# Routed experts: order of the two residual subtractions on VectorE, and a new semaphore for the packed third group of the down projection

A Trainium2 kernel in raw Bass, reviewed for correctness before it was run.

## The reference

~~~python
import numpy as np
import jax
import jax.numpy as jnp
def _softmax(x, axis=-1):
    return jax.nn.softmax(x, axis=axis)
def _gelu(x):
    return jax.nn.gelu(x, approximate=True)
def _silu(x):
    return jax.nn.silu(x)
def _sigmoid(x):
    return jax.nn.sigmoid(x)
def _layernorm(x, axis=-1, eps=1e-05):
    m = jnp.mean(x, axis=axis, keepdims=True)
    v = jnp.var(x, axis=axis, keepdims=True)
    return (x - m) / jnp.sqrt(v + eps)
def _scatter_add(tgt, idx, src, axis=0):
    return tgt.at[idx].add(src)
def _segment_sum(src, seg, n):
    return jax.ops.segment_sum(src, seg, n)
kernel_name = 'mk_recurrent_d1_jaxref_r2_116360'
def setup_inputs(seed: int=0):
    np.random.seed(seed)
    _w = jnp.asarray
    def _L0_attn_setup():
        import jax, jax.numpy as jnp
        import numpy as np
        def log_g(x):
            return jnp.where(x >= 0, jnp.log(jax.nn.relu(x) + 0.5), -jax.nn.softplus(-x))
        def _reference_tuple_inner(x, W1, b1, W2, b2, init_h):
            B, S, _ = x.shape
            Din = init_h.shape[0]
            proj = x @ W1 + b1
            hidden, forget_gate, input_gate = jnp.split(proj, 3, axis=-1)
            diff = jax.nn.softplus(-forget_gate) - jax.nn.softplus(-input_gate)
            log_coeffs = -jax.nn.softplus(diff)
            log_val_coeffs = -jax.nn.softplus(-diff)
            log_values = log_val_coeffs + log_g(hidden)
            prev_log_hidden = jnp.broadcast_to(log_g(init_h), (B, 1, Din))
            log_values = jnp.concatenate([prev_log_hidden, log_values], axis=1)
            log_coeffs = jnp.pad(log_coeffs, ((0, 0), (1, 0), (0, 0)))
            a_star = jnp.cumsum(log_coeffs, axis=1)
            log_h = a_star + jax.lax.cumlogsumexp(log_values - a_star, axis=1)
            out_h = jnp.exp(log_h[:, -S:])
            next_hidden = out_h[:, -1:]
            next_log_hidden = log_h[:, -1:]
            out = out_h @ W2 + b2
            return (out, next_hidden, next_log_hidden)
        key = jax.random.key(seed)
        ks = jax.random.split(key, 6)
        B, S, D, Din = (4, 2048, 512, 1024)
        x = jax.random.normal(ks[0], (B, S, D), jnp.float32)
        s1 = 1.0 / np.sqrt(D)
        W1 = jax.random.normal(ks[1], (D, 3 * Din), jnp.float32) * s1
        b1 = jax.random.normal(ks[2], (3 * Din,), jnp.float32) * s1
        b1 = b1.at[Din:2 * Din].add(1.0)
        s2 = 1.0 / np.sqrt(Din)
        W2 = jax.random.normal(ks[3], (Din, D), jnp.float32) * s2
        b2 = jax.random.normal(ks[4], (D,), jnp.float32) * s2
        init_h = jax.random.normal(ks[5], (Din,), jnp.float32)
        return {'x': x, 'W1': W1, 'b1': b1, 'W2': W2, 'b2': b2, 'init_h': init_h}
    _L0_attn_in = _L0_attn_setup()
    def _L0_ffn_setup():
        import jax, jax.numpy as jnp
        import numpy as np
        H = 512
        I = 1024
        E = 32
        B, S = (4, 1024)
        def _grouped_mm(a, w, group_sizes):
            return jax.lax.ragged_dot(a, w, group_sizes)
        def _swiglu(x, gw, uw, dw):
            return jax.nn.silu(x @ gw) * (x @ uw) @ dw
        key = jax.random.key(seed)
        ks = jax.random.split(key, 8)
        scale = 0.02
        inp = {'hidden_states': jax.random.normal(ks[0], (B, S, H), dtype=jnp.float32), 'gate_w': jax.random.normal(ks[1], (H, E), dtype=jnp.float32) * scale, 'shared_gate_w': jax.random.normal(ks[2], (H, I), dtype=jnp.float32) * scale, 'shared_up_w': jax.random.normal(ks[3], (H, I), dtype=jnp.float32) * scale, 'shared_down_w': jax.random.normal(ks[4], (I, H), dtype=jnp.float32) * scale, 'routed_gate_w': jax.random.normal(ks[5], (E, H, I), dtype=jnp.float32) * scale, 'routed_up_w': jax.random.normal(ks[6], (E, H, I), dtype=jnp.float32) * scale, 'routed_down_w': jax.random.normal(ks[7], (E, I, H), dtype=jnp.float32) * scale}
        return inp
    _L0_ffn_in = _L0_ffn_setup()
    _d = {'L0_attn_x': _L0_attn_in['x'], 'L0_attn_W1': _L0_attn_in['W1'], 'L0_attn_b1': _L0_attn_in['b1'], 'L0_attn_W2': _L0_attn_in['W2'], 'L0_attn_b2': _L0_attn_in['b2'], 'L0_attn_init_h': _L0_attn_in['init_h'], 'L0_ffn_gate_w': _L0_ffn_in['gate_w'], 'L0_ffn_shared_gate_w': _L0_ffn_in['shared_gate_w'], 'L0_ffn_shared_up_w': _L0_ffn_in['shared_up_w'], 'L0_ffn_shared_down_w': _L0_ffn_in['shared_down_w'], 'L0_ffn_routed_gate_w': _L0_ffn_in['routed_gate_w'], 'L0_ffn_routed_up_w': _L0_ffn_in['routed_up_w'], 'L0_ffn_routed_down_w': _L0_ffn_in['routed_down_w']}
    _x0 = _d['L0_attn_x']
    _d['L0_attn_x'] = jax.random.normal(jax.random.fold_in(jax.random.key(seed), 1), (8, 1024, 512), dtype=_x0.dtype)
    del _x0
    return _d
def reference(L0_attn_x, L0_attn_W1, L0_attn_b1, L0_attn_W2, L0_attn_b2, L0_attn_init_h, L0_ffn_gate_w, L0_ffn_shared_gate_w, L0_ffn_shared_up_w, L0_ffn_shared_down_w, L0_ffn_routed_gate_w, L0_ffn_routed_up_w, L0_ffn_routed_down_w):
    def _L0_attn_ref(x, W1, b1, W2, b2, init_h):
        import jax, jax.numpy as jnp
        import numpy as np
        def log_g(x):
            return jnp.where(x >= 0, jnp.log(jax.nn.relu(x) + 0.5), -jax.nn.softplus(-x))
        def _reference_tuple_inner(x, W1, b1, W2, b2, init_h):
            B, S, _ = x.shape
            Din = init_h.shape[0]
            proj = x @ W1 + b1
            hidden, forget_gate, input_gate = jnp.split(proj, 3, axis=-1)
            diff = jax.nn.softplus(-forget_gate) - jax.nn.softplus(-input_gate)
            log_coeffs = -jax.nn.softplus(diff)
            log_val_coeffs = -jax.nn.softplus(-diff)
            log_values = log_val_coeffs + log_g(hidden)
            prev_log_hidden = jnp.broadcast_to(log_g(init_h), (B, 1, Din))
            log_values = jnp.concatenate([prev_log_hidden, log_values], axis=1)
            log_coeffs = jnp.pad(log_coeffs, ((0, 0), (1, 0), (0, 0)))
            a_star = jnp.cumsum(log_coeffs, axis=1)
            log_h = a_star + jax.lax.cumlogsumexp(log_values - a_star, axis=1)
            out_h = jnp.exp(log_h[:, -S:])
            next_hidden = out_h[:, -1:]
            next_log_hidden = log_h[:, -1:]
            out = out_h @ W2 + b2
            return (out, next_hidden, next_log_hidden)
        return _reference_tuple_inner(x, W1, b1, W2, b2, init_h)[0]
    def _L0_ffn_ref(hidden_states, gate_w, shared_gate_w, shared_up_w, shared_down_w, routed_gate_w, routed_up_w, routed_down_w):
        import jax, jax.numpy as jnp
        import numpy as np
        H = 512
        I = 1024
        E = 32
        B, S = (4, 1024)
        def _grouped_mm(a, w, group_sizes):
            return jax.lax.ragged_dot(a, w, group_sizes)
        def _swiglu(x, gw, uw, dw):
            return jax.nn.silu(x @ gw) * (x @ uw) @ dw
        b, s, h = hidden_states.shape
        x = hidden_states.reshape(-1, h)
        shared_out = _swiglu(x, shared_gate_w, shared_up_w, shared_down_w)
        logits = x @ gate_w
        topk_ids = jnp.argmax(logits, axis=-1)
        topk_val = jnp.max(logits, axis=-1)
        scores = jax.nn.sigmoid(topk_val)[:, None]
        xs = x * scores
        tokens_per_expert = jnp.zeros((E,), jnp.int32).at[topk_ids].add(1)
        order = jnp.argsort(topk_ids)
        sorted_x = xs[order]
        g = _grouped_mm(sorted_x, routed_gate_w, tokens_per_expert)
        u = _grouped_mm(sorted_x, routed_up_w, tokens_per_expert)
        d = _grouped_mm(jax.nn.silu(g) * u, routed_down_w, tokens_per_expert)
        inv = jnp.argsort(order)
        routed_out = d[inv]
        return (shared_out + routed_out).reshape(b, s, h)
    x = L0_attn_x
    xn = _layernorm(x, axis=-1)
    s = _L0_attn_ref(xn, L0_attn_W1, L0_attn_b1, L0_attn_W2, L0_attn_b2, L0_attn_init_h)
    g = _silu(_L0_ffn_ref(xn, L0_ffn_gate_w, L0_ffn_shared_gate_w, L0_ffn_shared_up_w, L0_ffn_shared_down_w, L0_ffn_routed_gate_w, L0_ffn_routed_up_w, L0_ffn_routed_down_w))
    x = x + s * g
    return x
_drawn_inputs = setup_inputs
def setup_inputs(seed=0):
    import zlib
    import numpy as np
    out = dict(_drawn_inputs(seed))
    spreads = {}
    factors = {'L0_attn_W1': 4.117,
     'L0_attn_b1': 8.0,
     'L0_attn_b2': 8.0,
     'L0_attn_init_h': 8.0,
     'L0_ffn_gate_w': 3.762,
     'L0_ffn_routed_gate_w': 3.751,
     'L0_ffn_routed_up_w': 3.713,
     'L0_ffn_routed_down_w': 3.707,
     'L0_ffn_shared_gate_w': 3.348,
     'L0_ffn_shared_up_w': 3.277,
     'L0_ffn_shared_down_w': 3.277}
    for name, (base, spread) in spreads.items():
        noise = np.random.default_rng([zlib.crc32(name.encode()), seed]).standard_normal(out[name].shape)
        drawn = base * np.exp(spread * noise) if base else spread * noise
        out[name] = jnp.asarray(drawn.astype(out[name].dtype))
    for name, factor in factors.items():
        out[name] = (out[name] * factor).astype(out[name].dtype)
    return out
~~~

## The kernel before

This version failed with a data race:

~~~text
RaceCondition: Single-core race (core 0)
READ(thT_4356) without proper synchronization with prior op WRITE(thT_4356) which is DVE instruction #2004, but this READ is only synchronized with DVE instructions through #2003.
Prior Instruction I-9208 : DVE TensorTensor out=[dt.float32r@thT_4356_set+320:[[6144, 128], [1, 64]]] in=[dt.float32@th0_4348_set+256:[[384, 128], [1, 64]], dt.float32r@thT_4356_set+256:[[6144, 128], [1, 64]]] op=AluOpType.subtract 
Current Instruction I-9210 : DVE TensorTensor out=[dt.float32r@thT_4356_set+3072:[[6144, 128], [1, 384]]] in=[dt.float32@th0_4348_set:[[384, 128], [1, 384]], dt.float32r@thT_4356_set:[[6144, 128], [1, 384]]] op=AluOpType.subtract  update:S[thlo]++1
~~~

Parts that the change does not touch are left out, as marked.

~~~python
from contextlib import ExitStack
import concourse.bass as bass
from concourse import mybir
ALU = mybir.AluOpType
ACT = mybir.ActivationFunctionType
F32 = mybir.dt.float32
F32R = mybir.dt.float32r
BF16 = mybir.dt.bfloat16
I32 = mybir.dt.int32
U32 = mybir.dt.uint32
AX_X = mybir.AxisListType.X
P = 128
CHUNK = 512
TILES = CHUNK // P
EPS = 1e-5
UNIT = 32
PIECE = 384
SIZES = (8, 10, 12)
class Shapes:
    def __init__(self, x, W1, gate_w, sgw):
        self.B, self.S, self.D = x.shape
        self.T = self.B * self.S
# ... lines 23 to 33 left out
class Kit:
# ... lines 35 to 41 left out
    def sb(self, name, shape, dt=F32):
        return self.ctx.enter_context(self.nc.sbuf_tensor(name, shape, dt))
    def ps(self, name, shape, dt=F32):
        return self.ctx.enter_context(self.nc.psum_tensor(name, shape, dt))
    def sem(self, name):
        self.sems.append(self.nc.alloc_semaphore(name))
# ... lines 48 to 50 left out
def matmul_pairs(pe, out, w, x, start, stop):
    pe.matmul(out, w[0], x[0], start=start, stop=False)
    pe.matmul(out, w[0], x[1], start=False, stop=False)
    return pe.matmul(out, w[1], x[0], start=False, stop=stop)
def round_hi(act, hi, raw, done):
    act.activation(hi, raw, ACT.Copy).then_inc(done, 1)
def leave_lo(eng, lo, raw, hi, done):
    eng.tensor_tensor(lo, raw, hi, ALU.subtract).then_inc(done, 1)
def at_least(eng, sem, value):
    if not isinstance(value, int) or value > 0:
        eng.wait_ge(sem, value)
FIRST_PIECE, FIRST_UNIT, FIRST_THIRD, FULL, LAST = range(5)
def shared_sweep(nc, z, x, gate_w, sgw, suw, sdw, xT, xT_dram, xs_dram, ss_dram, onehot, ident, tok_dram,
                 slot, token, plan, b1, b1s, init_h, i0):
    NT, T = z.NT, z.T
    N = NT * z.E
    KD, NI, E, D, I, NCH = z.KD, z.NI, z.E, z.D, z.I, z.NCH
# ... lines 68 to 70 left out
    with ExitStack() as ctx:
# ... lines 72 to 75 left out
        QC = I // TILES
# ... lines 77 to 79 left out
        HALF = TILES // 2
# ... lines 81 to 114 left out
        TB = CHUNK // E
# ... lines 116 to 293 left out
        def _(pool):
# ... lines 295 to 301 left out
            def prep(c, j, it):
# ... lines 303 to 307 left out
                pool.wait_ge(newton, c * 5 + 2)
                pool.tensor_tensor(half[:], vrr[:], r0[:], ALU.mult).then_inc(newton, 1)
                pool.wait_ge(newton, c * 5 + 3)
                settle(pool, settled)
                pool.tensor_scalar(vr[:], half[:], -0.5, 1.5, ALU.mult, ALU.add).then_inc(newton, 1)
                pool.wait_ge(newton, c * 5 + 4)
                at_least(pool, xn_done, (c - 1) * TILES)
                at_least(pool, rs_done, c - 1)
                pool.tensor_tensor(rstd[:, j], vr[:], r0[:], ALU.mult).then_inc(newton, 1)
            def scale(c, j, it):
# ... lines 318 to 324 left out
                for q in range(TILES):
                    pool.tensor_scalar(x_in[:, j, q], x_in[:, j, q], mv[:, j, q, 0:1], rs[:, q:q + 1],
                                       ALU.subtract, ALU.mult).then_inc(xs_done, 1)
            def one(c, j, it, more, more2):
                if more2:
# ... lines 330 to 344 left out
        def _(act):
# ... lines 346 to 370 left out
            def h_hi(c, b):
                act.wait_ge(h_done, c * NI + b + 1)
                if b == 0:
                    at_least(act, y_mm, c * TILES)
                act.activation(hT[:, 0, b], h[:, b % 2], ACT.Copy).then_inc(hhi_done, 1)
            def one(c, j, it, more, more2):
                for b in range(NI):
# ... lines 378 to 391 left out
                for q in range(TILES):
                    act.wait_ge(y_mm, c * TILES + q + 1)
                    at_least(act, y_stored[q % 2], (c * (TILES // 2) + q // 2) * 16)
                    act.activation(y[:, q % 2], psY[q % 2][:], ACT.Copy).then_inc(y_copied, 1)
# ... lines 396 to 408 left out
        def _(dve):
# ... lines 410 to 429 left out
            def normalise(c, j, it):
# ... lines 431 to 435 left out
                for q in range(TILES):
                    if late(c):
                        dve.tensor_scalar(xn[:, q].rearrange("p (a k i) -> p a k i", a=KD, k=KD),
                                          by_quarter(x_in[:, j, q]), mv[:, j, q, 0:1], rstd[:, j, q:q + 1],
                                          ALU.subtract, ALU.mult).then_inc(xn_done, 1)
                        continue
                    dve.tensor_scalar(xn[:, q], x_in[:, j, q], mv[:, j, q, 0:1], rstd[:, j, q:q + 1],
                                      ALU.subtract, ALU.mult).then_inc(xn_done, 1)
            def turn(c, j, it, q):
                dve.wait_ge(quarters_loaded[q // HALF], (c - 1) * 16 * KD * KD)
                dve.transpose(xn[:, q], xq[:, q % HALF]).then_inc(quarters_turned, 1)
            def x_lo(c, j, it, q):
                dve.wait_ge(xhi_done, c * TILES + q + 1)
                sl = slice(q * P, (q + 1) * P)
                if late(c):
                    dve.tensor_tensor(by_block(xT[j][:, 1, :, sl]), turned_quarters(q), by_block(xT[j][:, 0, :, sl]),
                                      ALU.subtract).then_inc(xlo_done, 1)
                    return
                dve.tensor_tensor(xT[j][:, 1, :, sl], turned(c, q), xT[j][:, 0, :, sl], ALU.subtract)\
# ... lines 455 to 486 left out
            def h_lo(c, b):
                dve.wait_ge(hhi_done, c * NI + b + 1)
                dve.tensor_tensor(hT[:, 1, b], h[:, b % 2], hT[:, 0, b], ALU.subtract).then_inc(hlo_done, 1)
            steps = [0]
            def link(ins):
# ... lines 492 to 604 left out
        def _(pe):
# ... lines 606 to 643 left out
            def one(c, j, it, more, more2):
                first = isinstance(c, int) and c == 0
                for b in range(NI):
                    cols = slice(b * P, (b + 1) * P)
                    for m, bank, done, freed in ((0, psG[b % 2], g_mm, sg_done), (1, psU[b % 2], u_mm, h_done)):
# ... lines 649 to 651 left out
                        for kb in range(KD):
                            mm = matmul_pairs(pe, bank[:], (gup[0][:, m, kb, cols], gup[1][:, m, kb, cols]),
                                              (xT[j][:, 0, kb, :], xT[j][:, 1, kb, :]), kb == 0, kb == KD - 1)
                        mm.then_inc(done, 1)
                    if first and b == 0:
                        router(c, j, it)
# ... lines 658 to 667 left out
                for q in range(TILES):
                    sl = slice(q * P, (q + 1) * P)
                    at_least(pe, y_copied, c * TILES + q - 1)
                    for kb in range(NI):
                        if q == 0:
                            pe.wait_ge(hlo_done, c * NI + kb + 1)
                            if first and kb % 2 == 0:
                                pe.wait_ge(w_lo, order.index(("down", kb // 2)) + 1)
                        mm = matmul_pairs(pe, psY[q % 2][:], (hT[:, 0, kb, sl], hT[:, 1, kb, sl]),
                                          (dnp[0][:, kb, :], dnp[1][:, kb, :]), kb == 0, kb == NI - 1)
                    mm.then_inc(y_mm, 1)
                    if more and q == 0:
                        turn_logits(*nxt(c, j, it))
# ... lines 681 to 684 left out
def recurrence(nc, k, z, place, banks, xT, xT_dram, W1, b1s, W2, b2, i0, ss_dram, slot, token, tok_dram, plan,
               orders, listed, orders_done, lists_done):
    KD, NB, D, B, NCH = z.KD, z.NB, z.D, z.B, z.NCH
    CPS = z.S // CHUNK
    assert CPS == 2 and B >= 2
    UPS = CPS * NB
    SLOTS = UPS - 5
    ss_t = ss_dram.rearrange("(t p) d -> t p d", p=P)
    GI, GF, GH = 2, 1, 0
    SIGMOID_SET, TINY = "sigmoid_and_others", 1e-30
# ... lines 695 to 812 left out
    def scalar(act, in_last):
# ... lines 814 to 816 left out
        def split(U):
            act.wait_ge(scan_done, U + 1)
            act.wait_ge(out_mm, U)
            act.activation(hT[:, 0, :], hs[:], ACT.Copy).then_inc(hi_done, 1)
        def hi(kb):
            j, n = kb % 2, kb // 2 + 1
# ... lines 823 to 859 left out
    def vector(dve, after_lists, in_last, after_last):
# ... lines 861 to 876 left out
        def split(U):
            dve.wait_ge(hi_done, U + 1)
            dve.tensor_tensor(hT[:, 1, :], hs[:], hT[:, 0, :], ALU.subtract).then_inc(lo_done, 1)
        def output(c):
            for q in range(TILES):
                if q < TILES - 1:
                    dve.wait_ge(y_mm, c * (TILES - 1) + q + 1)
                else:
                    dve.wait_ge(out_mm, (c + 1) * NB)
# ... lines 886 to 921 left out
        def body(u0, seq, first):
            for n in range(UPS):
# ... lines 924 to 937 left out
                dve.wait_ge(b_done, U)
                dve.tensor_tensor(df[:], li[:], lf[:], ALU.subtract).then_inc(df_done, 1)
                dve.wait_ge(sh_done, U + 1)
                dve.scalar_tensor_tensor(gh[:], bank(n, 2)[:], bh5[:, kb:kb + 1], gh[:], ALU.add, ALU.max)\
# ... lines 942 to 946 left out
                if first and n >= NB:
                    for e in range((n - NB) * z.E // NB, (n - NB + 1) * z.E // NB):
                        list_expert(e)
                    if n == UPS - 1:
                        end_list()
                        after_lists(dve)
                if isinstance(seq, int) and seq == B - 1 and n == UPS - 4:
                    in_last(dve)
        body(0, 0, True)
# ... lines 956 to 962 left out
    def tensor(pe, before_last):
# ... lines 964 to 967 left out
        def outputs(U, n, c):
            kb = n % NB
            pe.wait_ge(hi_done, U + 1)
            if isinstance(U, int) and U < NB:
                pe.wait_ge(w2_lo, U + 1)
            if kb == 0:
                pe.wait_ge(y_done, c * TILES)
            for q in range(TILES):
                for w in w2:
                    pe.matmul(psY[q][:], hT[:, 0, q * P:(q + 1) * P], w[:, kb, :],
                              start=kb == 0 and w is w2[0], stop=False)
            pe.wait_ge(lo_done, U + 1)
            for q in range(TILES):
                mm = pe.matmul(psY[q][:], hT[:, 1, q * P:(q + 1) * P], w2[0][:, kb, :],
                               start=False, stop=kb == NB - 1)
                if kb == NB - 1 and q < TILES - 1:
                    mm.then_inc(y_mm, 1)
            mm.then_inc(out_mm, 1)
        def gate_mm(n, g, third, j, done):
            kb = n % NB
            cols = slice(third * z.DIN + kb * P, third * z.DIN + (kb + 1) * P)
            for kk in range(KD):
                mm = matmul_pairs(pe, bank(n, g)[:], (w1[0][:, kk, cols], w1[1][:, kk, cols]),
                                  (xT[j][:, 0, kk, :], xT[j][:, 1, kk, :]), kk == 0, kk == KD - 1)
            mm.then_inc(done, 1)
        def body(u0, seq, first):
            for n in range(UPS):
# ... lines 995 to 997 left out
                if first and n < NB:
                    pe.wait_ge(w1_lo, n + 1)
                if not (first and n < 2):
                    pe.wait_ge(g_done, U - 1)
                gate_mm(n, 0, GF, j, f_mm)
# ... lines 1003 to 1005 left out
                gate_mm(n, 2, GH, j, h_mm)
                if not (first and n == 0):
                    outputs(U - 1, (n - 1) % UPS, seq * CPS + (n - 1) // NB)
        sequences(pe, body)
        before_last(pe)
        outputs(B * UPS - 1, UPS - 1, NCH - 1)
    UNITS = B * UPS
# ... lines 1013 to 1017 left out
def recurrent_and_routed(nc, z, base, x, xT, xT_dram, W1, b1s, W2, b2, i0, slot, token, plan,
                         rgw, ruw, rdw, xs_dram, ss_dram, tok_dram, orders, listed, ident, out):
    KD, NI, D, E, T, NU = z.KD, z.NI, z.D, z.E, z.T, z.NU
    GROUPS = PIECE // P
    STEP = P // UNIT
    NQ = NI // 2
    KH = NI // 2
    MOST = z.MOST
    LEAST, MOST_UNITS = SIZES[0], SIZES[-1]
    D0, D1 = NQ, NQ + 1
    PARTS = NQ + 2
    RING = 3
    OWN = (NQ - 1, D0, D1)
    WIDE = (GROUPS - 1) * STEP + 1
# ... lines 1032 to 1034 left out
    with ExitStack() as ctx:
        k = Kit(nc, ctx)
        def place(name, shape, kib, dt=F32):
            return nc.alloc_sbuf_tensor_at(name, shape, dt, offset=base + int(kib * 1024))
        banks = [k.ps(f"bank{n}", [P, 512]) for n in range(8)]
        k.sb("region", [P, (198 - 32) * 256])
# ... lines 1041 to 1052 left out
        yo = [place(f"yo{g}", [P, D], 148 + 2 * g) for g in range(GROUPS)]
        hT = place("thT", [P, 2, NI, PIECE], 154, F32R)
        ss = [place(f"shared_and_s{g}", [P, 2 * D], 178 + 4 * g) for g in range(GROUPS)]
        xg = [place(f"xg{g}", [P, D], 190 + 2 * g) for g in range(GROUPS)]
        places = place("places", [P, NU // UNIT, UNIT], 196, I32)
        harmless = place("harmless", [P, D], 196)
        gather_at = k.sb("gather_at", [P, NU + 16], I32)
        scatter_at = k.sb("scatter_at", [P, NU + 16], I32)
        at_x = k.sb("at_x", [P, WIDE], I32)
        at_s = k.sb("at_s", [P, WIDE], I32)
        at_out = k.sb("at_out", [P, WIDE], I32)
        by_block = lambda bank: bank[:].rearrange("p (k t) -> p k t", k=KD)
        psX = by_block(banks[0])
        psG, psU, psY = banks[1:3], banks[3:5], banks[5:8]
        raw_loaded = [k.sem(f"raw_loaded{q}") for q in range(PARTS)]
        whi_done = [k.sem(f"whi_done{q}") for q in range(PARTS)]
        wlo_done = [k.sem(f"wlo_done{q}") for q in range(PARTS)]
        settled = k.sem("settled")
        places_loaded = k.sem("places_loaded")
        table = k.sem("table")
        xg_loaded = [k.sem(f"xg_loaded{g}") for g in range(GROUPS)]
        ss_loaded = [k.sem(f"ss_loaded{g}") for g in range(GROUPS)]
        xr_loaded = [k.sem(f"xr_loaded{g}") for g in range(GROUPS)]
        at_x_done = k.sem("at_x_done")
        at_s_done = k.sem("at_s_done")
        at_out_done = k.sem("at_out_done")
        turned_x = k.sem("turned_x")
        xhi = k.sem("txhi")
        xlo = k.sem("txlo")
        g_mm = k.sem("tg_mm")
        u_mm = k.sem("tu_mm")
        hhi = k.sem("thhi")
        hlo = k.sem("thlo")
        zs_done = [k.sem(f"zs_done{g}") for g in range(GROUPS)]
        zm_done = [k.sem(f"zm_done{g}") for g in range(GROUPS)]
        yo_done = [k.sem(f"yo_done{g}") for g in range(GROUPS)]
        yo_free = k.sem("yo_free")
        half_summed = k.sem("half_summed")
        sg_done = k.sem("tsg_done")
        h_done = k.sem("th_done")
        d0_mm = k.sem("td0_mm")
        y_mm = [k.sem(f"ty_mm{g}") for g in range(GROUPS)]
        z_done = [k.sem(f"z_done{g}") for g in range(GROUPS)]
        out_stored = [k.sem(f"out_stored{g}") for g in range(GROUPS)]
        block = ctx.enter_context(nc.Block())
        def order(eng, what, e, least, most):
            return eng.value_load(orders[0:1, what, bass.ds(e, 1)], min_val=least, max_val=most)
        def unit(u):
            return nc.s_assert_within(u, 0, NU, skip_runtime_bounds_check_because="the units of all experts are NU at most")
        def third(eng, n, there, absent):
            if isinstance(n, int):
                return there() if n > 2 * STEP else absent()
            with eng.If(n > 2 * STEP):
                there()
            with eng.Else():
                absent()
        def by_size(eng, n, body, sizes=SIZES):
            if len(sizes) == 1:
                return body(sizes[0])
            half = len(sizes) // 2
            with eng.If(n < sizes[half]):
                by_size(eng, n, body, sizes[:half])
            with eng.Else():
                by_size(eng, n, body, sizes[half:])
        def experts(eng, piece, own):
            def expert(e, split):
                p = order(eng, FIRST_PIECE, e, 0, E + MOST)
                full = order(eng, FULL, e, 0, MOST)
                n = order(eng, LAST, e, LEAST, MOST_UNITS)
                first = isinstance(e, int) and e == 0
                with eng.If(full > 0):
                    if first:
                        for q in OWN:
                            own(q)
                    with eng.Fori(0, MOST) as i:
                        with eng.If(full > i):
                            piece(p + i, e, MOST_UNITS, False, None)
                piece(p + full, e, n, split, full if first else None)
            eng.wait_ge(orders_done, 1)
            settle(eng, settled)
# ... lines 1133 to 1136 left out
        def own_part(eng, own, q, full):
            with eng.If(full < 1):
                own(q)
        def first_turned(g):
            return (psX, by_block(psG[1]), by_block(psU[0]))[g]
        def bank_x(p, g):
            return first_turned(g) if isinstance(p, int) and p == 0 else psX
        def raw_of(q, e):
            return first_raw[q][:] if isinstance(e, int) and e == 0 else raw[q % RING][:]
        def part(q, e):
            if q < D0:
                return [w[e].rearrange("(k p) i -> p k i", p=P)[:, :, q * 2 * P:(q + 1) * 2 * P] for w in (rgw, ruw)]
            half = rdw[e].rearrange("(k p) d -> p k d", p=P)[:, (q - D0) * KH:(q - D0 + 1) * KH, :]
            return [half[:, 0:KH // 2], half[:, KH // 2:KH]]
        def pair(tile):
            return tile.rearrange("p k n -> p (k n)").rearrange("p (m k n) -> p m k n", m=2, k=KD)
        def load_part(sp, q, e):
            for m, w in enumerate(part(q, e)):
                dst = pair(raw_of(q, e))[:, m] if q < D0 else raw_of(q, e)[:, 2 * m:2 * m + 2, :]
                sp.dma_start(dst, w).then_inc(raw_loaded[q], 16)
        @block.sync
        def _(sp):
# ... lines 1159 to 1179 left out
            with sp.Fori(2, E) as e:
                for q in range(PARTS):
                    if q < RING:
                        sp.wait_ge(wlo_done[q + RING], 2 * e)
                    else:
                        sp.wait_ge(wlo_done[q - RING], 2 * e + 2)
                    load_part(sp, q, e)
        HALVES = (slice(0, 2), slice(2, 4))
# ... lines 1188 to 1192 left out
        def split_lo(dve, q, e, halves=(0, 1)):
            for n in halves:
                dve.wait_ge(whi_done[q], 2 * e + n + 1)
                dve.tensor_tensor(wlo[q][:, HALVES[n]], raw_of(q, e)[:, HALVES[n]], whi[q][:, HALVES[n]], ALU.subtract)\
                    .then_inc(wlo_done[q], 1)
        @block.gpsimd
        def _(pool):
            def fetch(dst, src, at, done):
                pool.indirect_dma_start(out=dst, out_offset=None, in_=src,
                                        in_offset=bass.IndirectOffsetOnAxis(ap=at, axis=0)).then_inc(done, 16)
            def index(at, g, rows=P):
                return at[0:rows, g * STEP:g * STEP + 1]
# ... lines 1205 to 1216 left out
            def gathers(p, u, nxt):
# ... lines 1218 to 1226 left out
                for done, count in stored:
                    pool.wait_ge(done, count)
                pool.tensor_copy(at_s[:], gather_at[:, bass.ds(u, WIDE)]).then_inc(at_s_done, 1)
                pool.wait_ge(at_s_done, p + 1)
# ... lines 1231 to 1259 left out
            def expert(e):
# ... lines 1261 to 1265 left out
                SIZE = MOST_UNITS
                with pool.If(full > 0):
                    with pool.Fori(0, MOST) as i:
                        with pool.If(full > i):
                            at = unit(u + i * SIZE)
                            gathers(p + i, at, unit(u + (i + 1) * SIZE))
# ... lines 1272 to 1287 left out
            settle(pool, settled)
            with pool.If(n > 2 * STEP):
                pool.wait_ge(out_stored[2], (third + 2) * 16)
                settle(pool, settled)
# ... lines 1292 to 1294 left out
        def turned(g):
            return slice(g * P, (g + 1) * P)
        @block.scalar
        def _(act):
# ... lines 1299 to 1301 left out
            def own(q):
                split_hi(act, q, 0)
            recurrence_scalar(act, lambda act: own(0))
            act.sem_inc(sg_done, 2)
            for g in range(GROUPS):
                x_hi(0, g)
            for q in range(1, NQ - 1):
                own(q)
            def piece(p, e, n, split, full):
# ... lines 1311 to 1314 left out
                def h_hi(b):
                    act.wait_ge(h_done, p * NI + b + 3)
                    if b < KH:
                        act.wait_ge(d0_mm, p * 2 + 2)
                    else:
                        for g in range(GROUPS):
                            act.wait_ge(y_mm[g], p + 1)
                    act.activation(hT[:, 0, b], h[b % 2][:], ACT.Copy).then_inc(hhi, 1)
                def hi(q, halves=(0, 1)):
                    if split:
# ... lines 1325 to 1328 left out
                        elif q == D0:
                            act.wait_ge(d0_mm, p * 2 + 4)
                        else:
                            for g in range(GROUPS):
                                act.wait_ge(y_mm[g], p + 2)
                        split_hi(act, q, e + 1, halves)
                first = full is not None
                for b in range(NI):
                    silu(b)
                    if first and b == NI - 2:
                        hi(0)
                    if not first and b >= 2:
                        hi(b // 2 - 1, (b % 2,))
                    if b == NI - 1:
# ... lines 1343 to 1347 left out
                if first:
# ... lines 1349 to 1352 left out
                    hi(NQ - 1)
                else:
                    hi(NQ - 1, (0,))
                    x_hi(p + 1, 1)
# ... lines 1357 to 1363 left out
                gated(1)
                third(act, n, lambda: gated(2), lambda: act.sem_inc(zs_done[2], 1))
                hi(D1)
            experts(act, piece, own)
        @block.vector
        def _(dve):
            def x_lo(p, g):
                dve.wait_ge(xhi, p * GROUPS + g + 1)
                dve.tensor_tensor(xT[:, 1, :, turned(g)], bank_x(p, g), xT[:, 0, :, turned(g)], ALU.subtract)\
                    .then_inc(xlo, 1)
            def own(q):
                split_lo(dve, q, 0)
            def tables(dve):
                dve.wait_ge(places_loaded, 16 * STEP)
                dve.transpose(scatter_at[:, 0:NU], places[:].rearrange("p j r -> p (j r)")).then_inc(table, 1)
                dve.memset(gather_at[:, NU:NU + 16], 0).then_inc(table, 1)
                dve.memset(scatter_at[:, NU:NU + 16], T).then_inc(table, 1)
                dve.wait_ge(table, 3)
                dve.tensor_scalar(gather_at[:, 0:NU], scatter_at[:, 0:NU], T - 1, None, ALU.min).then_inc(table, 1)
            def tokens(dve):
                dve.wait_ge(*freed["scan"])
                dve.sem_inc(h_done, 1)
                for g in range(GROUPS):
                    x_lo(0, g)
                own(1)
            recurrence_vector(dve, tables, lambda dve: own(0), tokens)
            dve.wait_ge(*freed["outputs"])
            dve.sem_inc(h_done, 1)
            for g in range(GROUPS):
                dve.sem_inc(z_done[g], 1)
            for q in range(2, NQ - 1):
                own(q)
            def piece(p, e, n, split, full):
                first = full is not None
                def h_mul(b):
                    dve.wait_ge(sg_done, p * NI + b + 3)
                    dve.wait_ge(u_mm, p * NI + b + 1)
                    dve.tensor_tensor(h[b % 2][:], sg[b % 2][:], psU[b % 2][:, 0:PIECE], ALU.mult).then_inc(h_done, 1)
                def h_lo(b):
                    dve.wait_ge(hhi, p * NI + b + 1)
                    if not isinstance(n, int):
                        with dve.If(n < MOST_UNITS):
                            few = slice(2 * P, 2 * P + P // 2)
                            dve.tensor_tensor(hT[:, 0, b, 2 * P + P // 2:3 * P], h[b % 2][:, few], hT[:, 0, b, few],
                                              ALU.subtract)
                    dve.tensor_tensor(hT[:, 1, b], h[b % 2][:], hT[:, 0, b], ALU.subtract).then_inc(hlo, 1)
                def lo(q, halves=(0, 1)):
                    if split:
                        split_lo(dve, q, e + 1, halves)
                def total_packed():
                    dve.wait_ge(y_mm[2], p + 2)
                    dve.wait_ge(ss_loaded[2], (p + 1) * 16)
                    dve.wait_ge(yo_free, p + 1)
                    dve.tensor_tensor(yo[2][0:P // 2], psY[2][0:P // 2], ss[2][0:P // 2, 0:D], ALU.add)\
                        .then_inc(half_summed, 1)
                    dve.tensor_tensor(yo[2][0:P // 2], psY[2][P // 2:P], yo[2][0:P // 2], ALU.add).then_inc(z_done[2], 1)
                def total(g):
                    dve.wait_ge(y_mm[g], p + 2)
                    dve.wait_ge(ss_loaded[g], (p + 1) * 16)
                    dve.wait_ge(yo_free, p + 1)
                    dve.tensor_tensor(yo[g][:], psY[g][:], ss[g][:, 0:D], ALU.add).then_inc(z_done[g], 1)
                def result(g):
                    dve.wait_ge(zs_done[g], p + 1)
                    dve.tensor_tensor(yo[g][:], yo[g][:], ss[g][:, D:2 * D], ALU.mult).then_inc(zm_done[g], 1)
                    dve.wait_ge(zm_done[g], p + 1)
                    dve.wait_ge(xr_loaded[g], (p + 1) * 16)
                    dve.tensor_tensor(yo[g][:], yo[g][:], xr[g][:], ALU.add).then_inc(yo_done[g], 1)
                for b in range(NI):
                    h_mul(b)
                    if b == NI - 1:
                        x_lo(p + 1, 0)
                    h_lo(b)
                    if first and b in (0, 2, 4):
                        own_part(dve, own, OWN[b // 2], full)
                    if not first and b >= 2:
                        lo(b // 2 - 1, (b % 2,))
                if first:
                    lo(0)
                    x_lo(p + 1, 1)
                    lo(1)
                    x_lo(p + 1, 2)
                    lo(2)
                    lo(NQ - 1)
                else:
                    lo(NQ - 1, (0,))
                    x_lo(p + 1, 1)
# ... lines 1450 to 1452 left out
                def absent():
                    dve.sem_inc(z_done[2], 1)
                    dve.sem_inc(zm_done[2], 1)
                    dve.sem_inc(yo_done[2], 1)
                def last():
                    by_size(dve, n, lambda size: total(2) if size == MOST_UNITS else total_packed(), SIZES[1:])\
                        if not isinstance(n, int) else total(2)
                    result(2)
                total(0)
# ... lines 1462 to 1468 left out
        def _(pe):
# ... lines 1470 to 1475 left out
            def passed_x(p, g):
                pe.wait_ge(xlo, p * GROUPS + g)
                pe.sem_inc(turned_x, 1)
            def first_turns(pe):
                for g in range(GROUPS):
                    pe.wait_ge(xg_loaded[g], 16)
                    pe.wait_ge(*freed[("bank 0", "bank 2", "bank 3")[g]])
                    for kb in range(KD):
                        mm = pe.transpose(first_turned(g)[:, kb, :], xg[g][:, kb * P:(kb + 1) * P], ident[:])
                    mm.then_inc(turned_x, 1)
            recurrence_tensor(pe, first_turns)
            pe.sem_inc(d0_mm, 2)
            for g in range(GROUPS):
                pe.sem_inc(y_mm[g], 1)
            pe.wait_ge(*freed["bank 1"])
            pe.wait_ge(orders_done, 1)
            pe.wait_ge(lists_done, 2)
            settle(pe, settled)
            def up_part(p, e, n):
                N = n * UNIT
                def up(b, m, bank, done):
                    q, cols = b // 2, slice(b % 2 * P, b % 2 * P + P)
                    for kb in range(KD):
                        mm = matmul_pairs(pe, bank[b % 2][:, 0:N],
                                          [pair(w[q][:])[:, m, kb, cols] for w in (whi, wlo)],
                                          [xT[:, a, kb, 0:N] for a in range(2)], kb == 0, kb == KD - 1)
                    mm.then_inc(done, 1)
                for b in range(NI):
                    if b % 2 == 0:
                        pe.wait_ge(wlo_done[b // 2], 2 * e + 2)
                    pe.wait_ge(sg_done, p * NI + b + 1)
                    up(b, 0, psG, g_mm)
                    pe.wait_ge(h_done, p * NI + b + 1)
                    up(b, 1, psU, u_mm)
                    if b == NI - 2:
                        turn_x(p + 1, 0)
            def packed(half):
                q = D0 + half
                for kb in range(KH):
                    b = half * KH + kb
                    for w in (whi, wlo):
                        mm = pe.matmul(psY[2][:], hT[:, 0, b, 2 * P:3 * P], w[q][:, kb, :],
                                       start=b == 0 and w is whi, stop=b == NI - 1 and w is wlo)
                return mm
            def down_third(n, half, done):
                with pe.If(n > 2 * STEP):
                    by_size(pe, n, lambda size: (down(half, 2) if size == MOST_UNITS else packed(half)).then_inc(done, 1),
                            SIZES[1:])
                with pe.Else():
                    pe.sem_inc(done, 1)
            def down(half, g):
                q = D0 + half
                for kb in range(KH):
                    b = half * KH + kb
                    for a, w in ((0, whi), (0, wlo), (1, whi)):
                        mm = pe.matmul(psY[g][:], hT[:, a, b, g * P:(g + 1) * P], w[q][:, kb, :],
                                       start=b == 0 and a == 0 and w is whi, stop=b == NI - 1 and a == 1)
                return mm
            total = order(pe, FIRST_PIECE, E - 1, 0, E + MOST) + order(pe, FULL, E - 1, 0, MOST) + 1
            with pe.Fori(0, E + MOST) as p:
                with pe.If(total > p):
                    e = pe.value_load(listed[0:1, 0, bass.ds(p, 1)], min_val=0, max_val=E - 1)
                    n = pe.value_load(listed[0:1, 1, bass.ds(p, 1)], min_val=LEAST, max_val=MOST_UNITS)
                    pe.wait_ge(xlo, (p + 1) * GROUPS)
                    by_size(pe, n, lambda size: up_part(p, e, size))
                    pe.wait_ge(wlo_done[D0], 2 * e + 2)
                    pe.wait_ge(hlo, p * NI + KH)
                    pe.wait_ge(z_done[0], p + 1)
                    down(0, 0)
                    turn_x(p + 1, 1)
                    pe.wait_ge(z_done[1], p + 1)
                    down(0, 1).then_inc(d0_mm, 1)
                    pe.wait_ge(z_done[2], p + 1)
                    down_third(n, 0, d0_mm)
                    ahead = pe.value_load(listed[0:1, 1, bass.ds(p + 1, 1)], min_val=LEAST, max_val=MOST_UNITS)
                    third(pe, ahead, lambda: turn_x(p + 1, 2), lambda: passed_x(p + 1, 2))
                    pe.wait_ge(wlo_done[D1], 2 * e + 2)
                    pe.wait_ge(hlo, p * NI + NI)
                    for g in range(2):
                        down(1, g).then_inc(y_mm[g], 1)
                    down_third(n, 1, y_mm[2])
def moe_recurrent_kernel(nc, x, W1, b1, W2, b2, init_h, gate_w, sgw, suw, sdw, rgw, ruw, rdw, out):
    z = Shapes(x, W1, gate_w, sgw)
    xT_dram = nc.dram_tensor("xT_dram", [z.NCH, P, 2, z.KD, CHUNK], F32).ap()
    xs_dram = nc.dram_tensor("xs_dram", [z.T, z.D], F32).ap()
    ss_dram = nc.dram_tensor("ss_dram", [z.T, 2 * z.D], F32).ap()
    tok_dram = nc.dram_tensor("tok_dram", [z.ROWS * P, 1], I32).ap()
    with ExitStack() as ctx:
        k = Kit(nc, ctx)
        ident = k.sb("ident", [P, P])
        b1s = k.sb("b1s", [P, 3 * z.NB])
        i0 = k.sb("init_h_by_channel", [P, z.NB])
        slot = k.sb("slot", [P, z.NT], I32)
        token = k.sb("token", [P, z.NT], I32)
        plan = k.sb("plan", [P, 5, z.E])
        orders = k.sb("orders", [1, 5, z.E], I32)
        listed = k.sb("listed", [1, 2, z.E + z.MOST + 1], I32)
        base = (nc.sbuf_base + 31) // 32 * 32
        xT = [k.sb(f"xT{j}", [P, 2, z.KD, CHUNK], F32R) for j in range(2)]
        assert nc.sbuf_base == base + 32 * 1024
        with nc.sbuf_tensor("onehot", [P, z.NT, z.E], BF16) as onehot:
            shared_sweep(nc, z, x, gate_w, sgw, suw, sdw, xT, xT_dram, xs_dram, ss_dram, onehot, ident,
                         tok_dram, slot, token, plan, b1, b1s, init_h, i0)
        recurrent_and_routed(nc, z, base, x, xT, xT_dram, W1, b1s, W2, b2, i0, slot, token, plan,
                             rgw, ruw, rdw, xs_dram, ss_dram, tok_dram, orders, listed, ident, out)
_INS = ["L0_attn_x", "L0_attn_W1", "L0_attn_b1", "L0_attn_W2", "L0_attn_b2", "L0_attn_init_h",
        "L0_ffn_gate_w", "L0_ffn_shared_gate_w", "L0_ffn_shared_up_w", "L0_ffn_shared_down_w",
        "L0_ffn_routed_gate_w", "L0_ffn_routed_up_w", "L0_ffn_routed_down_w"]
def kernel(**inputs):
    import numpy as np
    import concourse.bacc as bacc
    from concourse.bass_utils import run_bass_kernel_spmd
    nc = bacc.Bacc("TRN2", target_bir_lowering=False, num_devices=1)
    arrays, args = {}, []
    for name in _INS:
        a = np.ascontiguousarray(inputs[name])
        arrays[f"in_{name}"] = a
        args.append(nc.dram_tensor(f"in_{name}", a.shape, mybir.dt.from_np(a.dtype), kind="ExternalInput").ap())
    args.append(nc.dram_tensor("out_0", inputs["L0_attn_x"].shape, F32, kind="ExternalOutput").ap())
# ... lines 1595 to 1598 left out
~~~

## The change

When an expert's last piece has fewer than 12 units, the third token group holds at most 64 tokens. The low halves of their activations are then stored beside the high halves, so that one packed pass of matmuls covers both. The change computes the whole low plane first from the untouched high plane, and only then writes the 64 low columns into the free half of the third group. Every block raises the new semaphore `remainder_beside` once on every path, and TensorE waits for it before the packed matmuls.

~~~diff
--- before.py
+++ after.py
@@ -1086,8 +1086,9 @@
         zs_done = [k.sem(f"zs_done{g}") for g in range(GROUPS)]
         zm_done = [k.sem(f"zm_done{g}") for g in range(GROUPS)]
         yo_done = [k.sem(f"yo_done{g}") for g in range(GROUPS)]
         yo_free = k.sem("yo_free")
+        beside = k.sem("remainder_beside")
         half_summed = k.sem("half_summed")
         sg_done = k.sem("tsg_done")
         h_done = k.sem("th_done")
         d0_mm = k.sem("td0_mm")
@@ -1400,14 +1401,17 @@
                     dve.wait_ge(u_mm, p * NI + b + 1)
                     dve.tensor_tensor(h[b % 2][:], sg[b % 2][:], psU[b % 2][:, 0:PIECE], ALU.mult).then_inc(h_done, 1)
                 def h_lo(b):
                     dve.wait_ge(hhi, p * NI + b + 1)
-                    if not isinstance(n, int):
-                        with dve.If(n < MOST_UNITS):
-                            few = slice(2 * P, 2 * P + P // 2)
-                            dve.tensor_tensor(hT[:, 0, b, 2 * P + P // 2:3 * P], h[b % 2][:, few], hT[:, 0, b, few],
-                                              ALU.subtract)
                     dve.tensor_tensor(hT[:, 1, b], h[b % 2][:], hT[:, 0, b], ALU.subtract).then_inc(hlo, 1)
+                    if isinstance(n, int):
+                        return dve.sem_inc(beside, 1)
+                    with dve.If(n < MOST_UNITS):
+                        few = slice(2 * P, 2 * P + P // 2)
+                        dve.tensor_tensor(hT[:, 0, b, 2 * P + P // 2:3 * P], h[b % 2][:, few], hT[:, 0, b, few],
+                                          ALU.subtract).then_inc(beside, 1)
+                    with dve.Else():
+                        dve.sem_inc(beside, 1)
                 def lo(q, halves=(0, 1)):
                     if split:
                         split_lo(dve, q, e + 1, halves)
                 def total_packed():
@@ -1508,19 +1512,20 @@
                     pe.wait_ge(h_done, p * NI + b + 1)
                     up(b, 1, psU, u_mm)
                     if b == NI - 2:
                         turn_x(p + 1, 0)
-            def packed(half):
+            def packed(p, half):
                 q = D0 + half
+                pe.wait_ge(beside, p * NI + (half + 1) * KH)
                 for kb in range(KH):
                     b = half * KH + kb
                     for w in (whi, wlo):
                         mm = pe.matmul(psY[2][:], hT[:, 0, b, 2 * P:3 * P], w[q][:, kb, :],
                                        start=b == 0 and w is whi, stop=b == NI - 1 and w is wlo)
                 return mm
-            def down_third(n, half, done):
+            def down_third(p, n, half, done):
                 with pe.If(n > 2 * STEP):
-                    by_size(pe, n, lambda size: (down(half, 2) if size == MOST_UNITS else packed(half)).then_inc(done, 1),
+                    by_size(pe, n, lambda size: (down(half, 2) if size == MOST_UNITS else packed(p, half)).then_inc(done, 1),
                             SIZES[1:])
                 with pe.Else():
                     pe.sem_inc(done, 1)
             def down(half, g):
@@ -1545,16 +1550,16 @@
                     turn_x(p + 1, 1)
                     pe.wait_ge(z_done[1], p + 1)
                     down(0, 1).then_inc(d0_mm, 1)
                     pe.wait_ge(z_done[2], p + 1)
-                    down_third(n, 0, d0_mm)
+                    down_third(p, n, 0, d0_mm)
                     ahead = pe.value_load(listed[0:1, 1, bass.ds(p + 1, 1)], min_val=LEAST, max_val=MOST_UNITS)
                     third(pe, ahead, lambda: turn_x(p + 1, 2), lambda: passed_x(p + 1, 2))
                     pe.wait_ge(wlo_done[D1], 2 * e + 2)
                     pe.wait_ge(hlo, p * NI + NI)
                     for g in range(2):
                         down(1, g).then_inc(y_mm[g], 1)
-                    down_third(n, 1, y_mm[2])
+                    down_third(p, n, 1, y_mm[2])
 def moe_recurrent_kernel(nc, x, W1, b1, W2, b2, init_h, gate_w, sgw, suw, sdw, rgw, ruw, rdw, out):
     z = Shapes(x, W1, gate_w, sgw)
     xT_dram = nc.dram_tensor("xT_dram", [z.NCH, P, 2, z.KD, CHUNK], F32).ap()
     xs_dram = nc.dram_tensor("xs_dram", [z.T, z.D], F32).ap()
~~~

## The check

The check is the build for the chip, then a run in the instruction-level simulator with its race detector on. The run must end, and the outputs must be finite and agree with the reference within bounds. The ways it can end:

A. it passes
B. a data race: two accesses to the same memory (SBUF, PSUM or DRAM) that nothing orders, a PSUM bank conflict among them
C. a semaphore race: a wait that different increments can meet, or an increment or clear that is not ordered with a wait and can change what the wait sees
D. deadlock or hang: instructions wait on each other for ever, whether the build finds the cycle, the simulator stops, or the run times out
E. NaN or inf turns up in an output or on the way
F. wrong values: finite, but they differ from the reference by more than the check allows
G. a read of memory that was never written or still holds another tile's data, or an access out of bounds
H. the build refuses the kernel: no space, an operand or instruction that the hardware rules do not allow, or a check of the builder such as low-precision accumulation
I. the chip stops the program with an error

## The review, before the run

**The reported race.** The old `h_lo` wrote `hT[:, 0, b, 2 * P + P // 2:3 * P]` and then read all of `hT[:, 0, b]` on the same engine with no wait. The full subtraction now comes first and sees only ScalarE's write, ordered by `dve.wait_ge(hhi, p * NI + b + 1)`. The 64-column subtraction reads columns 256–319 and writes 320–383, so it does not overlap itself. What remains is a write after an earlier read on one in-order engine. `h_mul(b + 2)` appears to overwrite what `h_lo(b)` read in `h` on the same terms. That is probably accepted.

**Counts of `beside`.** With NI = 8 and KH = 4, each `h_lo` raises it exactly once: static n, the If branch, or the Else branch. Piece p therefore takes it from 8p to 8p + 8. `packed` waits for 8p + 4 for half 0 and 8p + 8 for half 1. The increment sits on the producing instruction, and only VectorE raises it. A sequencer increment in the next piece follows waits that depend on later VectorE work, so it cannot overtake. No deadlock or ambiguous count found.

**n = 8.** VectorE writes the side columns, but TensorE takes the Else of `down_third` and never waits on `beside`. It reads only columns 0–255 there, so nothing conflicts. ScalarE's next overwrite of `hT[:, 0, b]` waits on `h_done` from a later VectorE instruction. That covers the side write.

**n = 12.** `down(half, 2)` reads both planes after the `hlo` wait, and no side columns are written. Safe.

**Packed arithmetic.** Ten units are 320 tokens, so group 2 has 64. PSUM rows 0–63 hold high times both weight planes, and rows 64–127 hold low times both. Adding the halves gives the product. The start and stop flags span half 0 to half 1 in a bank that `z_done[2]` protects. Safe.

**The sum of the packed halves.** `total_packed` is the least trustworthy place. Its first instruction writes `yo[2][0:P // 2]` with `.then_inc(half_summed, 1)`. The very next VectorE instruction is `dve.tensor_tensor(yo[2][0:P // 2], psY[2][P // 2:P], yo[2][0:P // 2], ALU.add)`, which reads those bytes.

No wait stands between them, and `half_summed` is raised with no matching wait at the place that needs one. The three earlier waits (`y_mm[2]`, `ss_loaded[2]`, `yo_free`) precede the first instruction and cannot cover it. The neighbouring `result` does this correctly with `dve.wait_ge(zm_done[g], p + 1)` between its two operations.

The race report for the old version shows that the detector does not accept VectorE program order for a read after a write. The Trainium skill's page "VectorE: DVE Perf Modes" says the same of silicon: the drain between operations does not make such a read safe without a semaphore.

**Is that path reached?** It needs n = 10, meaning 257–320 tokens in an expert's last piece. There are 8192 tokens over 32 experts, a mean of 256. Spread in the gate column norms plus sampling gives a standard deviation of very roughly 40. Many experts should land in that range. The previous run stopped at an `h_lo` of a short piece (b = 0), so it gives no evidence that `total_packed` has ever run cleanly.

**Other points.** Partitions 64–127 of `yo[2]` are not written by the packed sum, yet `result(2)` reads all 128. Those bytes are probably stale finite data, and they come after the unordered read. The operand shapes of `total_packed` are unchanged and were built before. One more semaphore should fit.

Chances: A 0.07, B 0.84, C 0.01, D 0.02, E 0.01, F 0.02, G 0.02, H 0.01, I 0.00.

Forecast: B

## The result

The version failed with a data race.

~~~text
RaceCondition: Single-core race (core 0)
WRITE(thT_4356) without proper synchronization with prior op READ(thT_4356) which is DVE instruction #2004, but this WRITE is only synchronized with DVE instructions through #2003.
Prior Instruction I-9214 : DVE TensorTensor wait:S[thhi]>=R[DVE_tmp_9209] out=[dt.float32r@thT_4356_set+3072:[[6144, 128], [1, 384]]] in=[dt.float32@th0_4348_set:[[384, 128], [1, 384]], dt.float32r@thT_4356_set:[[6144, 128], [1, 384]]] op=AluOpType.subtract  update:S[thlo]++1
Current Instruction I-9217 : DVE TensorTensor out=[dt.float32r@thT_4356_set+320:[[6144, 128], [1, 64]]] in=[dt.float32@th0_4348_set+256:[[384, 128], [1, 64]], dt.float32r@thT_4356_set+256:[[6144, 128], [1, 64]]] op=AluOpType.subtract  update:S[remainder_beside]++1
~~~

## The repair

A later version passed the same check. Against the failing version:

~~~diff
--- before.py
+++ after.py
@@ -1393,80 +1393,99 @@
             for g in range(GROUPS):
                 dve.sem_inc(z_done[g], 1)
             for q in range(2, NQ - 1):
                 own(q)
             def piece(p, e, n, split, full):
                 first = full is not None
                 def h_mul(b):
                     dve.wait_ge(sg_done, p * NI + b + 3)
                     dve.wait_ge(u_mm, p * NI + b + 1)
+                    if b >= 1:
+                        dve.wait_ge(hlo, p * NI + b)
+                    if b >= 2:
+                        dve.wait_ge(beside, p * NI + b - 1)
                     dve.tensor_tensor(h[b % 2][:], sg[b % 2][:], psU[b % 2][:, 0:PIECE], ALU.mult).then_inc(h_done, 1)
-                def h_lo(b):
-                    dve.wait_ge(hhi, p * NI + b + 1)
-                    dve.tensor_tensor(hT[:, 1, b], h[b % 2][:], hT[:, 0, b], ALU.subtract).then_inc(hlo, 1)
+                def remainder_beside(b):
                     if isinstance(n, int):
                         return dve.sem_inc(beside, 1)
                     with dve.If(n < MOST_UNITS):
                         few = slice(2 * P, 2 * P + P // 2)
                         dve.tensor_tensor(hT[:, 0, b, 2 * P + P // 2:3 * P], h[b % 2][:, few], hT[:, 0, b, few],
                                           ALU.subtract).then_inc(beside, 1)
                     with dve.Else():
                         dve.sem_inc(beside, 1)
+                def h_lo(b):
+                    dve.wait_ge(hhi, p * NI + b + 1)
+                    dve.tensor_tensor(hT[:, 1, b], h[b % 2][:], hT[:, 0, b], ALU.subtract).then_inc(hlo, 1)
                 def lo(q, halves=(0, 1)):
                     if split:
                         split_lo(dve, q, e + 1, halves)
                 def total_packed():
                     dve.wait_ge(y_mm[2], p + 2)
                     dve.wait_ge(ss_loaded[2], (p + 1) * 16)
                     dve.wait_ge(yo_free, p + 1)
-                    dve.tensor_tensor(yo[2][0:P // 2], psY[2][0:P // 2], ss[2][0:P // 2, 0:D], ALU.add)\
+                    dve.tensor_tensor(yo[2][:], psY[2][:], ss[2][:, 0:D], ALU.add)\
                         .then_inc(half_summed, 1)
+                    dve.wait_ge(half_summed, p + 1)
                     dve.tensor_tensor(yo[2][0:P // 2], psY[2][P // 2:P], yo[2][0:P // 2], ALU.add).then_inc(z_done[2], 1)
                 def total(g):
                     dve.wait_ge(y_mm[g], p + 2)
                     dve.wait_ge(ss_loaded[g], (p + 1) * 16)
                     dve.wait_ge(yo_free, p + 1)
                     dve.tensor_tensor(yo[g][:], psY[g][:], ss[g][:, 0:D], ALU.add).then_inc(z_done[g], 1)
                 def result(g):
                     dve.wait_ge(zs_done[g], p + 1)
                     dve.tensor_tensor(yo[g][:], yo[g][:], ss[g][:, D:2 * D], ALU.mult).then_inc(zm_done[g], 1)
                     dve.wait_ge(zm_done[g], p + 1)
                     dve.wait_ge(xr_loaded[g], (p + 1) * 16)
                     dve.tensor_tensor(yo[g][:], yo[g][:], xr[g][:], ALU.add).then_inc(yo_done[g], 1)
                 for b in range(NI):
                     h_mul(b)
+                    if b >= 1:
+                        remainder_beside(b - 1)
                     if b == NI - 1:
                         x_lo(p + 1, 0)
                     h_lo(b)
                     if first and b in (0, 2, 4):
                         own_part(dve, own, OWN[b // 2], full)
                     if not first and b >= 2:
                         lo(b // 2 - 1, (b % 2,))
+                dve.wait_ge(hlo, p * NI + NI)
+                settle(dve, settled)
+                remainder_beside(NI - 1)
                 if first:
                     lo(0)
                     x_lo(p + 1, 1)
                     lo(1)
                     x_lo(p + 1, 2)
                     lo(2)
                     lo(NQ - 1)
                 else:
                     lo(NQ - 1, (0,))
                     x_lo(p + 1, 1)
                     lo(NQ - 1, (1,))
                     x_lo(p + 1, 2)
                 lo(D0)
                 def absent():
+                    dve.sem_inc(half_summed, 1)
                     dve.sem_inc(z_done[2], 1)
                     dve.sem_inc(zm_done[2], 1)
                     dve.sem_inc(yo_done[2], 1)
+                def total_of(size):
+                    if size < MOST_UNITS:
+                        return total_packed()
+                    dve.sem_inc(half_summed, 1)
+                    total(2)
                 def last():
-                    by_size(dve, n, lambda size: total(2) if size == MOST_UNITS else total_packed(), SIZES[1:])\
-                        if not isinstance(n, int) else total(2)
+                    if isinstance(n, int):
+                        total_of(n)
+                    else:
+                        by_size(dve, n, total_of, SIZES[1:])
                     result(2)
                 total(0)
                 total(1)
                 result(0)
                 result(1)
                 third(dve, n, last, absent)
                 lo(D1)
             experts(dve, piece, own)
         @block.tensor
~~~

## Which parts matter

Each of these was run through the same check:

- only the part of the repair at lines 1414 to 1414 (from `def lo(q, halves=(0, 1)):`) of the failing version: deadlocked ("DeadlockException: Deadlock detected! / simulate(): machine quiescent with 25 timeline(s) still parked — deadlock: /   core 0 I-12637: parked on DeviceAcquire { device: Engine { engine: PE, component: WAIT_STAGE }, role: OTHER, parts: DeviceParts { mask: 65535, mode: 0 } }")
- the repair without its part at lines 1421 to 1423 (from `dve.tensor_tensor(yo[2][0:P // 2], psY[2][0:P // 2], ss[2][0:P // 2, 0`) of the failing version: failed with a data race ("RaceCondition: Single-core race (core 0) / READ(yo2_4355) without proper synchronization with prior op WRITE(yo2_4355) which is DVE instruction #2142, but this READ is only synchronized with DVE instructions through #2140. / Prior Instruction I-9856 : DVE TensorTensor wait:S[yo_free]>=R[DVE_tmp_9791] out=[dt.float32@yo2_4355_set:[[512, 64], [1, 512]]] in=[dt.float32@bank7_set:[[512, 64], [1, 512]], dt.float32@shared_and_s2_4359_set:[[1024, 64], [1, 512]]] op=AluOpType.add  update:S[half_summed]++1")
- the repair without its part at lines 1437 to 1437 (from `if b == NI - 1:`) of the failing version: deadlocked ("DeadlockException: Deadlock detected! / simulate(): machine quiescent with 31 timeline(s) still parked — deadlock: /   core 0 I-12105: parked on DeviceAcquire { device: Engine { engine: PE, component: WAIT_STAGE }, role: OTHER, parts: DeviceParts { mask: 65535, mode: 0 } }")
- the repair without its part at lines 1444 to 1444 (from `if first:`) of the failing version: deadlocked ("DeadlockException: Deadlock detected! / simulate(): machine quiescent with 30 timeline(s) still parked — deadlock: /   core 0 I-12219: parked on DeviceAcquire { device: Engine { engine: PE, component: WAIT_STAGE }, role: OTHER, parts: DeviceParts { mask: 65535, mode: 0 } }")
- the repair without its part at lines 1458 to 1463 (from `dve.sem_inc(z_done[2], 1)`) of the failing version: deadlocked ("DeadlockException: Deadlock detected! / simulate(): machine quiescent with 42 timeline(s) still parked — deadlock: /   core 0 I-12420: parked on DeviceAcquire { device: Engine { engine: PE, component: WAIT_STAGE }, role: OTHER, parts: DeviceParts { mask: 65535, mode: 0 } }")
- only the part of the repair at lines 1421 to 1423 (from `dve.tensor_tensor(yo[2][0:P // 2], psY[2][0:P // 2], ss[2][0:P // 2, 0`) of the failing version: failed with a data race, as before

## Why

**The fault.** The changed `h_lo` issues two VectorE instructions on the same bytes with nothing to make the second wait for the first:

- `dve.tensor_tensor(hT[:, 1, b], h[b % 2][:], hT[:, 0, b], ALU.subtract).then_inc(hlo, 1)` reads the whole of `hT[:, 0, b]`.
- The instruction under `with dve.If(n < MOST_UNITS):` then writes `hT[:, 0, b, 2 * P + P // 2:3 * P]`, which is part of what was read.

The message matches this pair. A row of `thT` is 6144 = 2 × 8 × 384 elements. The output at +3072 is plane 1, block 0, and the prior input at +0 with 384 elements is plane 0, block 0. The current output at +320 with 64 elements covers columns 320–383 of that same block, so this is `b = 0`.

`hlo` is raised by the first instruction, but VectorE does not wait on it before the second. The last wait passed is `dve.wait_ge(hhi, p * NI + b + 1)`. It covers VectorE only as far as `h_mul(0)`, whose `h_done` let ScalarE write the high half. That fits "synchronized with DVE instructions through #2003", with #2004 being the full subtraction.

The old version had a read after a write here. Swapping the two instructions turned it into a write after a read, which the detector also refuses. The new semaphore `beside` orders TensorE behind VectorE and does nothing between these two instructions.

**What removes it.** The side subtraction moves out of `h_lo` into `remainder_beside`, called one block later. Between `h_lo(b)` and `remainder_beside(b)` now stands `h_mul(b + 1)` with `dve.wait_ge(hlo, p * NI + b)`, which there evaluates to `p * NI + b + 1`. That is the completion of `h_lo(b)`. The last block gets `dve.wait_ge(hlo, p * NI + NI)` before `remainder_beside(NI - 1)`. These are real waits on completion, so they order the accesses and do not merely silence the check.

The runs show that the pieces belong together:

- With only the new `def h_lo` at line 1414, the later definition hides the one that raises `beside`. By the code, nothing raises it, so `packed` can never pass its wait. The run deadlocked.
- Without the call in the loop (line 1437), `h_mul(2)` of piece 0 comes first in VectorE's order and waits for `beside` to reach 1. The only call left stands later, after the loop, on the same engine. The run deadlocked.
- Without the lines at 1444, each piece raises `beside` 7 times instead of 8. By the count, `packed` for half 1 of piece 0 would lack one. Failing that, `h_mul(2)` of piece 1 would wait for 9 with 8 raised. The run deadlocked; which wait stopped it is not shown.

**A second race.** `total_packed` reads `yo[2][0:P // 2]` straight after writing it. Leaving out lines 1421–1423 of the repair reports a race on `yo2` whose prior instruction is that write; the reading instruction is not printed, but by the code the second add is the next to read those bytes. `dve.wait_ge(half_summed, p + 1)` cures it. It needs one increment for every piece, which `absent` and `total_of` supply; the repair without those lines (1458–1463) deadlocked. Lines 1421–1423 do not cure the reported race: applied alone, they left a data race as before.

**Not settled.** No run leaves out only the waits in `h_mul`. By code order the `hlo` wait already covers the earlier side read of `h`, so the `beside` wait there may be redundant (not run). What `settle` contributes is not shown. Nor is it shown whether the sum over all 128 rows of `yo[2]` was needed by itself.

## On a chip

For the reported pair, nothing shown proves harm. The Trainium skill's page "VectorE: DVE Perf Modes" measures stale data for a read after a write without a semaphore, but gives no measurement for a write after a read, and its drain diagram puts the earlier instruction's last input before the next one starts. The same page adds that a next instruction which is not held starts earlier, so harm is not ruled out either. The second race, in `total_packed`, is the read-after-write kind which that page says the drain does not make safe.

## The review in hindsight

The letter was right, but the place was not the one that failed. The review looked at the failing pair and let it go: "What remains is a write after an earlier read on one in-order engine. `h_mul(b + 2)` appears to overwrite what `h_lo(b)` read in `h` on the same terms. That is probably accepted."

The terms are not the same. `h_hi(b + 1)` waits for `h_done` at `p * NI + b + 4`. With the two extra increments before the pieces, that means `h_mul(b + 1)` has finished, and it follows `h_lo(b)` on VectorE. `h_lo(b + 1)` then waits for `hhi`. So `h_mul(b + 2)` is ordered behind `h_lo(b)` through ScalarE. Between the full subtraction and the side write there is only a branch. Following the chain of waits for both cases would have shown the difference.

The review took the old message to mean that program order fails for a read after a write. It did not work out whether the same prefix rule, "only synchronized with DVE instructions through", applies to a write after a read.

Its chosen place, `total_packed`, was a real race. The run without lines 1421–1423 reports a race on `yo2` whose prior instruction is the write the review named. It was not the first failure.

## What to carry to other kernels

When a race on one engine is mended by swapping two instructions, check the pair again in the new order: a read after a write becomes a write after a read, and this detector refused both here, where no wait, direct or through another engine, covered the first instruction's completion. When an existing pattern is used as proof that an order is accepted, follow its semaphores first, because it may be ordered through another engine. When a wait counts increments per piece, make every path raise it the same number of times; the runs that left one out deadlocked.
